# A change to a kernel

A Trainium2 kernel in raw Bass. Each change is traced through the code before it is run; then its result is given, and at the end why.

## The inputs

From the reference program:

~~~python
kernel_name = 'mk_adaln_attn_ffn_d1_seqx_r4_553b1d'
~~~

The reference program's inputs, by name, type and shape:

~~~text
x: float32 [8, 512, 256]
cond_1024: float32 [8, 256]
L0_cond_Wx: float32 [256, 256]
L0_cond_Wh: float32 [256, 256]
L0_cond_b: float32 [256]
L0_attn_A_log: float32 [64]
L0_attn_D: float32 [256]
L0_attn_C_re: float32 [256, 64]
L0_attn_C_im: float32 [256, 64]
L0_attn_log_dt: float32 [256]
L0_cond2_W_f: float32 [256, 256]
L0_cond2_b_f: float32 [256]
L0_cond2_W_i: float32 [256, 256]
L0_cond2_b_i: float32 [256]
L0_cond2_W_h: float32 [256, 256]
L0_cond2_b_h: float32 [256]
L0_ffn_router_w: float32 [256, 16]
L0_ffn_router_b: float32 [16]
L0_ffn_w_gate: float32 [16, 256, 352]
L0_ffn_w_up: float32 [16, 256, 352]
L0_ffn_w_down: float32 [16, 352, 256]
L0_ffn_sw_gate: float32 [256, 352]
L0_ffn_sw_up: float32 [256, 352]
L0_ffn_sw_down: float32 [352, 256]
~~~

## The kernel

This version passes the check below. Parts that the changes do not touch are left out, as marked.

~~~python
from contextlib import ExitStack
import concourse.bass as bass
from concourse import mybir
F32 = mybir.dt.float32
I32 = mybir.dt.int32
BF16 = mybir.dt.bfloat16
F32R = mybir.dt.float32r
ACT = mybir.ActivationFunctionType
ALU = mybir.AluOpType
AX = mybir.AxisListType
P = 128
B, S, D = 8, 512, 256
C = D // P
TB = S // P
R = B * TB
Q = 32
J = P // Q
W = D // J
FILL = 256
G = 8
NST = 64
NH = NST // Q
NG = D // J
CG = 4
NCH = NG // CG
F = 352
FT = [(0, 128), (128, 128), (256, 96)]
NE, K = 16, 2
# ... lines 29 to 31 left out
DX = D + 1
# ... lines 33 to 40 left out
TURNS = [[(0, t, 6, t) for t in range(4)], [(1, t, 7, t) for t in range(4)], [(c, 4, 6, c) for c in range(2)]]
EARLY = 2
def build(nc, x_tok, x_steps, h0_rec, h0_gate, wx_d, wh_d, b_rec_d, a_bc_d, a_q_d, dt_bc_d, dt_q_d, c_q_d, d_k_d,
# ... lines 44 to 48 left out
    with ExitStack() as ctx:
        def sb(name, shape, dt=F32):
            return ctx.enter_context(nc.sbuf_tensor(name, shape, dt))
        def sem(name):
            return ctx.enter_context(nc.semaphore(name))
        xtok = sb("xtok", [P, R, D])
        wx = sb("wx", [P, C, D])
        wh = sb("wh", [P, C, D])
        brow = sb("brow", [1, D])
        h0r = sb("h0r", [P, C, B])
# ... lines 59 to 64 left out
        d_k = sb("d_k", [P, NCH])
# ... lines 66 to 69 left out
        rw = sb("rw", [P, C, NE])
        rb = sb("rb", [P, NE])
        ident = sb("ident", [P, P])
        consts = sb("consts", [P, 8])
        iota_t = sb("iota_t", [P, P])
        tri = sb("tri", [P, 2, P])
# ... lines 76 to 81 left out
        xst = sb("xst", [P, 2, C, G, B])
        zt = sb("zt", [P, 2, W])
        hring = sb("hring", [P, 2 * G, C, B])
        shared = ExitStack()
        big = shared.enter_context(nc.sbuf_tensor("big", [P, R * D], F32))
        uT = big[:, :].rearrange("p (k t b) -> p k t b", k=C, b=B)
        hidT = big[:, :].rearrange("p (c r t) -> p c r t", c=C, t=P)
        tok = shared.enter_context(nc.sbuf_tensor("tok", [P, R * DX], F32))
        u_tok = tok[:, 0:R * D].rearrange("p (g j r) -> p g j r", j=J, r=R)
        hid_tok = tok[:, :].rearrange("p (r d) -> p r d", d=DX)
        mid = shared.enter_context(nc.sbuf_tensor("mid", [P, R * D], F32))
# ... lines 93 to 107 left out
        qx = part(6144, [2, CG * NH, P])
# ... lines 109 to 111 left out
        ysb = part(10240, [2, CG, P])
        ctmp = part(11264, [CG * NH, B])
        cblk = part(11328, [CG, NH, J])
        ksb = part(11392, [P])
        gbuf = part(0, [2, 8, 512])
        rt = part(0, [14, R * NE])
        sm = part(7168, [16, R])
        idx = arena[:, 7680:7680 + 4 * R].bitcast(I32).rearrange("p (k r) -> p k r", k=4)
        wt = part(7808, [2, R])
        lgT = part(8000, [2, 512])
        swg = part(9100, [C, F])
# ... lines 123 to 130 stand in the diff
        yo = arena[:, 0:2560].rearrange("p (z t d) -> p z t d", z=2, t=CT)
        ew = arena[:, 2560:2560 + 2 * EW].rearrange("p (z w) -> p z w", z=2)
        back = (big[:, :].rearrange("p (r d) -> p r d", d=D), tok[:, 0:R * D].rearrange("p (r d) -> p r d", d=D))
        shared.close()
        def place(name, shape, dt=F32R):
            return ctx.enter_context(nc.sbuf_tensor(name, shape, dt))
# ... lines 137 to 149 left out
        gate_of = lambda w: w[:, 0:C * F].rearrange("p (c f) -> p c f", c=C)
        up_of = lambda w: w[:, C * F:2 * C * F].rearrange("p (c f) -> p c f", c=C)
# ... lines 152 to 164 stand in the diff
        s_xs = [sem("s_xs0"), sem("s_xs1")]
        s_kst = sem("s_kst")
# ... lines 167 to 173 left out
        loads = ((wx, wx_d), (brow, b_rec_d), (tri, tri_d), (wh, wh_d), (h0r, h0_rec), (a_q, a_q_d), (dt_q, dt_q_d), (a_bc, a_bc_d),
                 (dt_bc, dt_bc_d), (c_q, c_q_d), (d_k, d_k_d), (consts, consts_d), (iota_t, iota_t_d))
# ... lines 176 to 181 stand in the diff
                sp.dma_start(xst[:, z], x_steps[z]).then_inc(s_xs[z], 16)
            for dst, src in loads:
# ... lines 184 to 187 left out
            kv = k_pad[:, P:2 * P].rearrange("(c q j) t -> j c q t", c=J, j=CG)
            def ahead(i, z):
                sp.wait_ge(s_xdone, 2 * i + z + 1)
                sp.dma_start(xst[:, z], x_steps[bass.ds(2 * i + 2 + z, 1)].rearrange("o p k t b -> (o p) k t b")).then_inc(s_xs[z], 16)
            with sp.Fori(0, NCH) as i:
                for z in range(2):
                    ahead(i, z)
                sp.wait_ge(s_kev, i + 1)
                for j in range(CG):
                    sp.dma_start(kv[j, :, bass.ds(i, 1)].rearrange("c q t -> (c q) t"), ksb[Q * j:Q * j + J]).then_inc(s_kst, 16)
                sp.dma_start(results[bass.ds(i * (K * N // NCH), K * N // NCH)].rearrange("(p t d) c -> p t (d c)", p=P, d=2), zero[:].unsqueeze(1).to_broadcast([P, K * N // NCH // P // 2, 2 * D])).then_inc(s_yz, 16)
            with sp.Fori(NCH, NCH + PIECES) as i:
                for z in range(2):
                    ahead(i, z)
                sp.dma_start(xtok[:, bass.ds(i * (R // PIECES) - NCH * (R // PIECES), R // PIECES)], x_tok[:, bass.ds(i * (R // PIECES) - NCH * (R // PIECES), R // PIECES)]).then_inc(s_x, 16)
# ... lines 203 to 207 left out
            sp.wait_ge(s_kst, 16 + 16 * CG * NCH)
            kt = bass.AP(k_pad.tensor, 1, [[1, P], [2 * P * NG, J], [2 * P, NG], [1, P]])
            def toeplitz(z, chunk):
                for g in range(CG):
                    sp.dma_start(tp[:, z, g, :, 0:P], kt[:, :, bass.ds(chunk * CG + g, 1), :].rearrange("p j o t -> p j (o t)")).then_inc(s_t0[z], 16)
# ... lines 213 to 216 left out
            with sp.Fori(1, NCH // 2) as i:
                for z in range(2):
                    sp.wait_ge(s_tmm, 2 * i + z - 1)
                    toeplitz(z, 2 * i + z)
            if stage == 1:
                sp.wait_ge(s_x1, NCH)
                sp.dma_start(out, xtok[:]).then_inc(s_out, 16)
                sp.wait_ge(s_out, 16)
                return
            if stage == 2:
                sp.wait_ge(s_hid, 2 * B)
                sp.dma_start(out.rearrange("p r d -> p (r d)"), big[:]).then_inc(s_out, 16)
                sp.wait_ge(s_out, 16)
                return
            sp.wait_ge(s_x1, NCH)
            sp.dma_start(swg, sh_gate).then_inc(s_sw, 16)
            sp.dma_start(swu, sh_up).then_inc(s_sw, 16)
            sp.dma_start(swd, sh_down).then_inc(s_sw, 16)
            def weights(z, e):
                sp.dma_start(gate_of(ew[:, z]), ex_gate[bass.ds(e, 1)].rearrange("o p c f -> (o p) c f")).then_inc(s_ew[z], 16)
                sp.dma_start(up_of(ew[:, z]), ex_up[bass.ds(e, 1)].rearrange("o p c f -> (o p) c f")).then_inc(s_ew[z], 16)
                sp.dma_start(down_of(ew[:, z]), ex_down[bass.ds(e, 1)].rearrange("o p c f -> (o p) c f")).then_inc(s_ew[z], 16)
            def inputs(z, e):
                sp.dma_start(xg[:, z], slots_in[bass.ds(e * CAP, CAP)].rearrange("(t p) d -> p t d", p=P)).then_inc(s_xg[z], 16)
# ... lines 241 to 253 left out
            for z in range(2):
                sp.wait_ge(s_yst[z], 8 * CT * NE)
            sp.wait_ge(s_edn, CT * NE)
# ... lines 257 to 259 left out
            for g in range(R // BACK):
                sp.wait_ge(s_comb, K * BACK * (g + 1))
                sp.dma_start(out[:, BACK * g:BACK * g + BACK], xtok[:, BACK * g:BACK * g + BACK]).then_inc(s_out, 16)
            sp.wait_ge(s_out, 16 * (R // BACK))
        @block.gpsimd
        def _(pool):
# ... lines 266 to 268 left out
            def decay_args(z, chunk, done):
                d = dta_q[:, bass.ds(CG * chunk, CG), :].rearrange("p g h -> p (g h)")
                pool.tensor_tensor(qx[:, z], d.unsqueeze(2).to_broadcast([P, CG * NH, P]), iota_t[:].unsqueeze(1).to_broadcast([P, CG * NH, P]), ALU.mult).then_inc(done, 1)
            def power_args(z, chunk):
                pool.tensor_tensor(tp[:, z, :, :, P:P + NST].rearrange("p g j n -> p (g j) n"), dt_bc[:, bass.ds(CG * chunk, CG), :].rearrange("p g j -> p (g j)").unsqueeze(2).to_broadcast([P, CG * J, NST]),
                                   a_bc[:].unsqueeze(1).to_broadcast([P, CG * J, NST]), ALU.mult).then_inc(s_pa, 1)
# ... lines 275 to 281 left out
            pool.wait_ge(s_kmm, NCH)
# ... lines 283 to 287 left out
            def conv_args(s, z):
                pool.wait_ge(s_zero, 1)
                pool.wait_ge(s_tmm, s + 1)
                power_args(z, s + 2)
                pool.wait_ge(s_zero, 1)
                pool.wait_ge(s_qmm, 2 * s + 2)
# ... lines 294 to 299 left out
            def gate_products(n, b, z):
# ... lines 301 to 304 left out
                pool.tensor_tensor(v(4), v(0), v(2), ALU.mult).then_inc(s_ap, 1)
# ... lines 306 to 308 left out
                pool.tensor_tensor(v(5), v(1), v(2), ALU.mult).then_inc(s_ip, 1)
# ... lines 310 to 312 left out
                pool.tensor_tensor(v(5), v(5), v(3), ALU.mult).then_inc(s_new, 1)
# ... lines 314 to 317 left out
            def scaled_new(n, z):
# ... lines 319 to 321 left out
                pool.tensor_tensor(gbuf[:, z, 5], gbuf[:, z, 5], gbuf[:, z, 7], ALU.mult).then_inc(s_w, 1)
            def hidden_sum(n, b, z):
                pool.wait_ge(s_zero, 1)
                pool.wait_ge(s_cs, n + 1)
                pool.tensor_tensor(hidT[:, z, bass.ds(TB * b, TB), :].rearrange("p r t -> p (r t)"), gbuf[:, z, 7], gbuf[:, z, 6], ALU.add).then_inc(s_hid, 1)
# ... lines 327 to 331 left out
            hidden_sum(2 * B - 2, B - 1, 0)
            scaled_new(2 * B - 1, 1)
# ... lines 334 to 351 stand in the diff
            for k in range(K):
                if k >= 1:
                    pool.wait_ge(s_sc, 16 * R * k)
                pool.tensor_copy(hid_tok[:, :, D], rows_to[:, k]).then_inc(s_rows, 1)
                pool.wait_ge(s_rows, k + 1)
                for r in range(R):
                    pool.indirect_dma_start(out=slots_in[:, :], out_offset=bass.IndirectOffsetOnAxis(ap=idx[:, k, r:r + 1], axis=0),
                                            in_=hid_tok[:, r, :], in_offset=None, bounds_check=NE * CAP - 1, oob_is_err=False).then_inc(s_sc, 16)
            def weights_lo(i, z, wait):
                pool.wait_ge(s_zero, 1)
                pool.wait_ge(s_whi, 2 * i + z + 1)
                if wait:
# ... lines 364 to 379 left out
            pool.wait_ge(s_smm, 3 * B)
            pool.wait_ge(s_yz, 16 * NCH)
            weights_lo(0, 0, False)
            for e in range(NE):
                expert(e // 2, e % 2, e < 2, e + 1 < NE)
        @block.tensor
        def _(pe):
            pe.wait_ge(s_ps0, 1)
            pe.wait_ge(s_zero, 1)
            zero16 = zero[:].bitcast(BF16)
            def keep_up(columns):
                nc.tensor.matmul(ps[:, 6, 0:columns], zero16[:, 0:P], zero16[:, 0:columns], start=True, stop=True)
# ... lines 392 to 406 stand in the diff
                keep_up(512)
            pe.wait_ge(s_const, LOADED)
            pe.wait_ge(s_xs[0], 16)
            for t in range(G):
                last = xpart(0, t)
            last.then_inc(s_xdone, 1)
# ... lines 413 to 422 stand in the diff
                        if t == 0:
                            pe.wait_ge(s_xs[1 - bank], 16 * i + 16 + 16 * bank)
                        last = xpart(1 - bank, t)
                        if t == G - 1:
                            last.then_inc(s_xdone, 1)
                    if kernel and n == 11:
                        pe.wait_ge(s_ps0, 1)
# ... lines 430 to 434 left out
            with pe.Fori(0, NCH) as i:
                for bank in range(2):
                    steps(i, bank, True, True)
            with pe.Fori(NCH, IT - 1) as i:
                for bank in range(2):
                    steps(i, bank, True, False)
            for bank in range(2):
                steps(IT - 1, bank, bank == 0, False)
            pe.wait_ge(s_hist, 2 * IT)
            pe.wait_ge(s_late, LATE)
            n = 0
            for tb in range(TB):
# ... lines 447 to 453 stand in the diff
                        n += 1
            def own_block(s, z, wait):
                pe.wait_ge(s_ust, s + 1)
                pe.wait_ge(s_pe, s + 1)
                pe.wait_ge(s_t0[z], 8 * CG * (s - z) + 16 * CG)
                for g in range(CG):
                    if wait and g % 2 == 0:
                        pe.wait_ge(s_y, 2 * s - 3 + g // 2)
                    o = (g % 2) * (P + NST)
# ... lines 463 to 467 left out
                last.then_inc(s_tmm, 1)
                keep_up(128)
            def carried(s, z):
                pe.wait_ge(s_ps0, 1)
                pe.wait_ge(s_xc, s + 1)
                pe.wait_ge(s_qe, s + 1)
                for g in range(CG):
# ... lines 475 to 479 left out
                    if g % 2 == 1:
                        last.then_inc(s_qmm, 1)
                    keep_up(128)
            def by_time(s, z, wait):
                pe.wait_ge(s_y, 2 * s + 2)
                if wait:
                    pe.wait_ge(s_x1, s - 1)
                for g in range(CG):
                    last = nc.tensor.transpose(ps[:, 4 + z, g * P:(g + 1) * P], ysb[:, z, g], ident[:])
# ... lines 489 to 495 stand in the diff
            for s in (2, 3):
                own_block(s, s % 2, True)
                carried(s - 1, 1 - s % 2)
                by_time(s - 2, s % 2, False)
            with pe.Fori(2, NCH // 2) as i:
# ... lines 501 to 509 left out
            def x1_turned(b):
                for c in range(C):
                    if b >= 4:
                        pe.wait_ge(s_hev, 2 * (b - 4) + c + 1)
# ... lines 514 to 518 left out
            def hid_turned(b):
                pe.wait_ge(s_hid, 2 * b + 2)
                for c in range(C):
                    if b + 3 < B:
                        pe.wait_ge(s_x1ev, 2 * (b + 3) + c + 1)
                    else:
                        pe.wait_ge(s_hev, 2 * (b - 1) + c + 1)
                    for tb in range(TB):
                        last = nc.tensor.transpose(ps[:, 6 + c, tb * P:(tb + 1) * P], hidT[:, c, 4 * b + tb, :], ident[:])
                    last.then_inc(s_htr, 1)
            pe.wait_ge(s_x1, NCH)
            x1_turned(0)
            for b in range(B):
# ... lines 532 to 534 left out
                for z in range(2):
                    if b >= 1:
                        pe.wait_ge(s_fic, 3 * (2 * b + z) - 3)
                    for q in range(3):
                        for c in range(C):
                            last = nc.tensor.matmul(ps[:, 3 * z + q, :], gw[:, q, c, z * P:(z + 1) * P], x1T[:, c, 4 * b:4 * b + 4, :].rearrange("p r t -> p (r t)"), start=c == 0, stop=c == C - 1)
# ... lines 541 to 585 stand in the diff
                    if u == 2:
                        pe.wait_ge(s_xev, 6 * i + 3 * z + 1)
                    for c, t, bank, at in TURNS[u]:
                        last = nc.tensor.transpose(ps[:, bank, at * P:(at + 1) * P], xg[:, z, t, c * P:(c + 1) * P], ident[:])
                    last.then_inc(s_xtr, 1)
            def expert(i, z, first, more):
                pe.wait_ge(s_xev, 6 * i + 3 * z + 3)
                pe.wait_ge(s_wlo, 2 * i + z + 1)
                for m in range(6):
                    hf, f = m // 3, m % 3
                    f0, fw = FT[f]
# ... lines 597 to 625 left out
        def _(act):
            act.preload_act_table(ACT.Tanh)
# ... lines 628 to 630 left out
            nc.scalar.activation(dt_bc[:], dt_bc[:], ACT.Exp).then_inc(s_dtm, 1)
            nc.scalar.activation(dt_q[:], dt_q[:], ACT.Exp).then_inc(s_dtm, 1)
            act.wait_ge(s_dta, 1)
# ... lines 634 to 641 stand in the diff
                        last = nc.scalar.activation(qx[:, 0, n - 2], qx[:, 0, n - 2], ACT.Exp, scale=-1.0)
                        if n == 1 + CG * NH:
                            last.then_inc(s_kqe, 1)
            with act.Fori(0, NCH) as i:
# ... lines 646 to 677 stand in the diff
            def x1_out(b):
                for c in range(C):
                    act.wait_ge(s_zero, 1)
                    act.wait_ge(s_x1tr, 2 * b + c + 1)
                    nc.scalar.activation(x1T[:, c, bass.ds(TB * b, TB), :], ps[:, 6 + c, :].rearrange("p (r t) -> p r t", r=TB), ACT.Copy).then_inc(s_x1ev, 1)
            def gates(n, z, wait):
                act.wait_ge(s_gmm, n + 1)
                if wait:
# ... lines 686 to 688 left out
            def hid_out(b):
                for c in range(C):
                    act.wait_ge(s_zero, 1)
                    act.wait_ge(s_htr, 2 * b + c + 1)
                    nc.scalar.activation(hid_tok[:, bass.ds(TB * b, TB), c * P:(c + 1) * P], ps[:, 6 + c, :].rearrange("p (r d) -> p r d", r=TB), ACT.Copy).then_inc(s_hev, 1)
# ... lines 694 to 703 left out
                    gates(2 * b + z, z, True)
                hid_out(b - 2)
# ... lines 706 to 730 stand in the diff
                for p in parts:
                    at = (gate_of, up_of, down_of)[p]
                    last = nc.scalar.activation(at(ew_hi[:, z]), at(ew[:, z]), ACT.Copy)
                if 2 in parts:
                    last.then_inc(s_whi, 1)
            def inputs_hi(i, z, units):
                for u in units:
                    act.wait_ge(s_xtr, 6 * i + 3 * z + u + 1)
                    c, t, bank, at = TURNS[u][0]
# ... lines 740 to 745 left out
            def expert(i, z, first, more):
                def product_hi(m):
                    hf, f = m // 3, m % 3
                    fw = FT[f][1]
                    act.wait_ge(s_eact, 12 * i + 6 * z + m + 1)
                    nc.scalar.activation(eact_hi[0:fw, f, hf * HALF:(hf + 1) * HALF], eprod[0:fw, m % 2], ACT.Copy).then_inc(s_ehi, 1)
                def results_out(t):
# ... lines 753 to 755 left out
                    nc.scalar.activation(yo[:, z, t], ps[:, 4 + (z + t) % 2, 0:D], ACT.Copy).then_inc(s_eev, 1)
                for m in range(6):
                    fw = FT[m % 3][1]
# ... lines 759 to 761 left out
                    nc.scalar.activation(esil[0:fw, m % 2], ps[0:fw, m % 2, 0:HALF], ACT.Silu).then_inc(s_esil, 1)
# ... lines 763 to 778 left out
            with act.Fori(1, NE // 2 - 1) as i:
                for z in range(2):
                    expert(i, z, False, True)
            for z in range(2):
                expert(NE // 2 - 1, z, False, z == 0)
        @block.vector
        def _(dve):
            chain = [0]
            def link(ins):
# ... lines 788 to 797 stand in the diff
                c = c_q[:, bass.ds(CG * i, CG), :].rearrange("p g h -> p (g h)")
                nc.vector.tensor_tensor(cblk.rearrange("p g h j -> p (g h) j"), c.unsqueeze(2).to_broadcast([P, CG * NH, J]), consts[:, 0:J].unsqueeze(1).to_broadcast([P, CG * NH, J]), ALU.mult).then_inc(s_kc, 1)
# ... lines 800 to 815 stand in the diff
                    if n == G:
                        keep(i, 0)
# ... lines 818 to 821 left out
                keep(i, 1)
            with dve.Fori(0, NCH) as i:
# ... lines 824 to 839 stand in the diff
                dve.wait_ge(s_tmm, chunk + 1)
                for hb in range(2):
                    last = nc.vector.transpose(stt[:, z].rearrange("p (hb gn) r -> p hb (gn r)", hb=2)[:, hb].rearrange("p (g n) -> p g n", g=2),
                                               ps[:, 2 * z + hb, 0:2 * (P + NST)].rearrange("p (g t) -> p g t", g=2)[:, :, P:P + NST])
                link(last)
                sv = stt[:, z].rearrange("p n (b t) -> p n b t", t=TB)
                lv = lam[:, bass.ds(CG * chunk, CG), :].rearrange("p g h -> p (g h)").unsqueeze(2).to_broadcast([P, CG * NH, B])
                for tb in range(1, TB - 1):
                    link(nc.vector.tensor_tensor(ctmp, sv[:, :, :, tb - 1], lv, ALU.mult))
                    link(nc.vector.tensor_tensor(sv[:, :, :, tb], sv[:, :, :, tb], ctmp, ALU.add))
                cv = c_q[:, bass.ds(CG * chunk, CG), :].rearrange("p g h -> p (g h)").unsqueeze(2).unsqueeze(3).to_broadcast([P, CG * NH, B, TB - 1])
                nc.vector.tensor_tensor(xc[:, z].rearrange("p n (b t) -> p n b t", t=TB)[:, :, :, 1:TB], sv[:, :, :, 0:TB - 1], cv, ALU.mult).then_inc(s_xc, 1)
            def add_x(chunk, z):
                dve.wait_ge(s_ytr, chunk + 1)
                for j in range(J):
# ... lines 855 to 861 stand in the diff
            for z in range(2):
                states(z, z)
# ... lines 864 to 867 left out
            with dve.Fori(1, NCH // 2 - 1) as i:
# ... lines 869 to 882 left out
            def sums(n, z):
                dve.wait_ge(s_w, n + 1)
                nc.vector.tensor_tensor_scan(gbuf[:, z, 7], gbuf[:, z, 5], zeros, 0.0, ALU.add, ALU.add).then_inc(s_cs, 1)
# ... lines 886 to 890 left out
            def products(n, b, z):
# ... lines 892 to 894 left out
                nc.vector.tensor_tensor_scan(v(7)[:, ::-1], v(4)[:, ::-1], zeros, 1.0, ALU.mult, ALU.add).then_inc(s_q, 1)
# ... lines 896 to 913 left out
            def shared_sum(b):
                dve.wait_ge(s_sdn, b + 1)
                dve.wait_ge(s_hadd, 2 * b + 2)
# ... lines 917 to 923 left out
            dve.wait_ge(s_ltr, 1)
# ... lines 925 to 944 left out
            nc.vector.tensor_tensor(v(9), v(4), v(5), ALU.add).then_inc(s_cnt, 1)
# ... lines 946 to 967 left out
            for b in range(1, B):
                if b >= EARLY:
                    for f, (f0, fw) in enumerate(FT):
                        nf = 3 * b + f
                        dve.wait_ge(s_ssil, nf + 1)
                        dve.wait_ge(s_sdn, b)
                        nc.vector.tensor_tensor(sact3[0:fw, f], ssil[0:fw, nf % 2], ps[0:fw, 2 + nf % 2, :], ALU.mult).then_inc(s_sact, 1)
                shared_sum(b)
            def inputs_lo(i, z):
                for u, tiles in enumerate(TURNS):
                    dve.wait_ge(s_xhi, 6 * i + 3 * z + u + 1)
                    c, t, bank, at = tiles[0]
# ... lines 980 to 986 left out
            def expert(i, z, first, more):
                def product_lo(m):
                    hf, f = m // 3, m % 3
                    fw = FT[f][1]
                    dve.wait_ge(s_ehi, 12 * i + 6 * z + m + 1)
                    at = slice(hf * HALF, (hf + 1) * HALF)
                    nc.vector.tensor_tensor(eact_lo[0:fw, f, at], eprod[0:fw, m % 2], eact_hi[0:fw, f, at].bitcast(F32), ALU.subtract).then_inc(s_elo, 1)
                for m in range(6):
                    fw = FT[m % 3][1]
# ... lines 996 to 998 left out
                    nc.vector.tensor_tensor(eprod[0:fw, m % 2], esil[0:fw, m % 2], ps[0:fw, 2 + m % 2, 0:HALF], ALU.mult).then_inc(s_eact, 1)
# ... lines 1000 to 1012 left out
            for g in range(R // BACK):
                dve.wait_ge(s_back[g], 16 * K)
                for k in range(K):
                    for r in range(BACK * g, BACK * g + BACK):
                        if k >= 1:
                            dve.wait_ge(s_comb, K * BACK * g + (k - 1) * BACK + r % BACK + 1)
                        nc.vector.scalar_tensor_tensor(xtok[:, r], back[k][:, r], wt[:, k, r:r + 1], xtok[:, r], ALU.mult, ALU.add).then_inc(s_comb, 1)
STAGE = 0
def kernel(x, cond_1024, L0_cond_Wx, L0_cond_Wh, L0_cond_b, L0_attn_A_log, L0_attn_D, L0_attn_C_re, L0_attn_C_im,
# ... lines 1022 to 1039 left out
    d_k = np.zeros((J, Q, NCH), f32)
# ... lines 1041 to 1047 left out
    tri = np.stack([np.triu(np.ones((P, P)), 1), np.ones((P, P))], 1).astype(f32)
# ... lines 1049 to 1089 left out
~~~

## The check

Each version is built for the chip and then run in the instruction-level simulator with its race detector on. The run must end, and the outputs must be finite and agree with the reference within bounds. A version can fail by a data race, a semaphore race, a deadlock, NaN or inf, wrong values, a read of memory that it has not written, or a refusal by the build. The simulator fills memory that was never written with NaN and refuses most reads of bytes that still belong to an earlier tile.

## Change 1, to the kernel above

~~~diff
--- before.py
+++ after.py
@@ -123,8 +123,9 @@
         swu = part(9804, [C, F])
         swd = part(10508, [3, D])
         sact3 = mid[:, 6416:7952].rearrange("p (f t) -> p f t", f=3)
-        sup = mid[:, 3840:4864].rearrange("p (z t) -> p z t", z=2)
         ssil = part(8000, [2, 512])
+        early_sil = mid[:, 0:1536].rearrange("p (z t) -> p z t", z=3)
+        early_up = mid[:, 2576:4112].rearrange("p (z t) -> p z t", z=3)
         xg = mid[:, 0:XG].rearrange("p (z t d) -> p z t d", z=2, t=CT)
         esil = mid[:, 5136:5776].rearrange("p (z t) -> p z t", z=2)
         eprod = mid[:, 5776:6416].rearrange("p (z t) -> p z t", z=2)
@@ -152,13 +153,13 @@
         down_of = lambda w: w[:, 2 * C * F:EW].rearrange("p (f d) -> p f d", f=3)
         ps = ctx.enter_context(nc.psum_tensor("ps", [P, 8, 512], F32))
         names = """s_const s_x s_ps0 s_zero s_dtm s_dta s_lam s_kq s_kqe s_kc s_kmm s_kev s_sum s_zt s_h s_xdone s_hist
-            s_utr s_uev s_ust s_pa s_pe s_qa s_qe s_tmm s_st s_xc s_qmm s_y s_ytr s_x1 s_c s_out
+            s_utr s_uev s_uea s_ust s_pa s_pe s_qa s_qe s_tmm s_st s_xc s_qmm s_y s_ytr s_x1 s_c s_out
             s_x1tr s_x1ev s_gmm s_fic s_r s_ap s_ip s_new s_q s_w s_cs s_hid s_htr s_hev s_hadd s_lg s_lge s_ltr s_z s_e s_cnt s_rank s_idx
             s_sw s_smm s_ssil s_sact s_sdn s_sacc s_sc s_zf
             s_yz s_rows s_dest s_xtr s_xhi s_xev s_whi s_wlo s_emm s_esil s_eact s_ehi s_elo s_edn s_eev s_comb""".split()
         sems = {n: sem(n) for n in names}
         (s_const, s_x, s_ps0, s_zero, s_dtm, s_dta, s_lam, s_kq, s_kqe, s_kc, s_kmm, s_kev, s_sum, s_zt, s_h, s_xdone, s_hist,
-         s_utr, s_uev, s_ust, s_pa, s_pe, s_qa, s_qe, s_tmm, s_st, s_xc, s_qmm, s_y, s_ytr, s_x1, s_c, s_out,
+         s_utr, s_uev, s_uea, s_ust, s_pa, s_pe, s_qa, s_qe, s_tmm, s_st, s_xc, s_qmm, s_y, s_ytr, s_x1, s_c, s_out,
          s_x1tr, s_x1ev, s_gmm, s_fic, s_r, s_ap, s_ip, s_new, s_q, s_w, s_cs, s_hid, s_htr, s_hev, s_hadd, s_lg, s_lge, s_ltr, s_z, s_e, s_cnt, s_rank, s_idx,
          s_sw, s_smm, s_ssil, s_sact, s_sdn, s_sacc, s_sc, s_zf,
          s_yz, s_rows, s_dest, s_xtr, s_xhi, s_xev, s_whi, s_wlo, s_emm, s_esil, s_eact, s_ehi, s_elo, s_edn, s_eev, s_comb) = [sems[n] for n in names]
@@ -176,6 +177,16 @@
         late = ((ident, ident_d), (h0g, h0_gate), (gw, gate_w), (gb, gate_b), (rw, router_w), (rb, router_b),
                 (resets, resets_d), (iota_e, iota_e_d), (rows_to, rows_to_d))
         LOADED, LATE = 16 * len(loads), 16 * len(late)
+        def sums_at(group, t):
+            return ps[:, 2 * group + t % 2, t // 2 * W:(t // 2 + 1) * W]
+        def u_out(engine, copy, half, done):
+            for n in range(half, 2 * C * TB, 2):
+                tb, k, bq = n // (2 * C), n // 2 % C, n % 2
+                engine.wait_ge(s_utr, n + 1)
+                for j in range(J):
+                    last = copy(u_tok[:, Q * k:Q * k + Q, j, :].rearrange("p g (b t) -> p g b t", t=TB)[:, :, 4 * bq:4 * bq + 4, tb],
+                                ps[:, 2 + n % 4, :].rearrange("p (b j g) -> p j g b", b=4, j=J)[:, j])
+                last.then_inc(done, 1)
         @block.sync
         def _(sp):
             for z in range(2):
@@ -334,18 +345,23 @@
             hidden_sum(2 * B - 1, B - 1, 1)
             if stage == 2:
                 return
-            for n in range(2 * B):
-                b, c = n // 2, n % 2
-                pool.wait_ge(s_hev, n + 1)
-                pool.tensor_tensor(xtok[:, 4 * b:4 * b + 4, c * P:(c + 1) * P], xtok[:, 4 * b:4 * b + 4, c * P:(c + 1) * P],
-                                   hid_tok[:, 4 * b:4 * b + 4, c * P:(c + 1) * P], ALU.add).then_inc(s_hadd, 1)
-            for b in range(EARLY):
+            def add_hidden(b):
+                for c in range(C):
+                    pool.wait_ge(s_hev, 2 * b + c + 1)
+                    pool.tensor_tensor(xtok[:, 4 * b:4 * b + 4, c * P:(c + 1) * P], xtok[:, 4 * b:4 * b + 4, c * P:(c + 1) * P],
+                                       hid_tok[:, 4 * b:4 * b + 4, c * P:(c + 1) * P], ALU.add).then_inc(s_hadd, 1)
+            def early_products(b):
                 for f, (f0, fw) in enumerate(FT):
-                    nf = 3 * b + f
-                    pool.wait_ge(s_ssil, nf + 1)
+                    pool.wait_ge(s_ssil, 3 * b + f + 1)
                     if b >= 1:
                         pool.wait_ge(s_sdn, b)
-                    pool.tensor_tensor(sact3[0:fw, f], ssil[0:fw, nf % 2], sup[0:fw, nf % 2], ALU.mult).then_inc(s_sact, 1)
+                    pool.tensor_tensor(sact3[0:fw, f], early_sil[0:fw, f], early_up[0:fw, f], ALU.mult).then_inc(s_sact, 1)
+            early_products(0)
+            for b in range(B // 2):
+                add_hidden(b)
+            early_products(1)
+            for b in range(B // 2, B):
+                add_hidden(b)
             pool.wait_ge(s_zf, 16 * NE)
             pool.wait_ge(s_idx, 1)
             pool.wait_ge(s_late, LATE)
@@ -392,15 +408,15 @@
             def kernel_sums():
                 for h in range(NH):
                     for j in range(CG):
-                        last = nc.tensor.matmul(ps[Q * j:Q * j + J, 2, 0:P], cblk[:, j, h], qx[:, 0, NH * j + h], start=h == 0, stop=h == NH - 1, tile_position=(0, Q * j))
+                        last = nc.tensor.matmul(ps[Q * j:Q * j + J, 4, 0:P], cblk[:, j, h], qx[:, 0, NH * j + h], start=h == 0, stop=h == NH - 1, tile_position=(0, Q * j))
                 last.then_inc(s_kmm, 1)
             def xpart(bank, t):
                 for k in range(C):
                     for j in range(J):
-                        nc.tensor.matmul(ps[Q * j:Q * j + B, bank, t * W:(t + 1) * W], xst[:, bank, k, t], wx[:, k, j * W:(j + 1) * W],
-                                         start=t == 0 and k == 0, stop=False, skip_group_check=True, tile_position=(0, Q * j))
+                        nc.tensor.matmul(sums_at(bank, t)[Q * j:Q * j + B], xst[:, bank, k, t], wx[:, k, j * W:(j + 1) * W],
+                                         start=t < 2 and k == 0, stop=False, skip_group_check=True, tile_position=(0, Q * j))
                 for j in range(J):
-                    last = nc.tensor.matmul(ps[Q * j:Q * j + B, bank, t * W:(t + 1) * W], tri[0:1, 1, 0:B], brow[:, j * W:(j + 1) * W],
+                    last = nc.tensor.matmul(sums_at(bank, t)[Q * j:Q * j + B], tri[0:1, 1, 0:B], brow[:, j * W:(j + 1) * W],
                                             start=False, stop=False, skip_group_check=True, tile_position=(0, Q * j))
                 return last
             for _ in range(WARM):
@@ -413,10 +429,10 @@
             def steps(i, bank, more, kernel):
                 for t in range(G):
                     n = bank * G + t
-                    pe.wait_ge(s_h, 2 * G * i + n + 1)
                     for k in range(C):
+                        pe.wait_ge(s_h, 4 * G * i + 2 * n + k + 1)
                         for j in range(J):
-                            last = nc.tensor.matmul(ps[Q * j:Q * j + B, bank, t * W:(t + 1) * W], hring[:, (n - 1) % (2 * G), k], wh[:, k, j * W:(j + 1) * W],
+                            last = nc.tensor.matmul(sums_at(bank, t)[Q * j:Q * j + B], hring[:, (n - 1) % (2 * G), k], wh[:, k, j * W:(j + 1) * W],
                                                     start=False, stop=True, skip_group_check=True, tile_position=(0, Q * j))
                     last.then_inc(s_sum, 1)
                     if more:
@@ -447,7 +463,7 @@
                 for k in range(C):
                     for bq in range(2):
                         if n >= 4:
-                            pe.wait_ge(s_uev, n - 3)
+                            pe.wait_ge((s_uev, s_uea)[n % 2], (n - 4) // 2 + 1)
                         for b in range(4):
                             last = nc.tensor.transpose(ps[:, 2 + n % 4, b * P:(b + 1) * P], uT[:, k, S - (tb + 1) * P:S - tb * P, 4 * bq + b], ident[:])
                         last.then_inc(s_utr, 1)
@@ -489,7 +505,8 @@
                 last.then_inc(s_ytr, 1)
                 for _ in range(2):
                     keep_up(512)
-            pe.wait_ge(s_uev, 16)
+            pe.wait_ge(s_uev, 8)
+            pe.wait_ge(s_uea, 8)
             own_block(0, 0, False)
             own_block(1, 1, False)
             carried(0, 0)
@@ -541,45 +558,56 @@
                     last.then_inc(s_gmm, 1)
                 if b >= 2:
                     hid_turned(b - 2)
-            hid_turned(B - 2)
-            hid_turned(B - 1)
             if stage == 2:
                 return
             pe.wait_ge(s_fic, 6 * B)
-            for b in range(B):
-                for c in range(C):
-                    last = nc.tensor.matmul(ps[Q * (b % J):Q * (b % J) + NE, b // J, :].rearrange("p (r t) -> p r t", r=TB), rw[:, c], hidT[:, c, 4 * b:4 * b + 4, :],
-                                            start=c == 0, stop=c == C - 1, tile_position=(0, Q * (b % J)))
-            last.then_inc(s_lg, 1)
-            pe.wait_ge(s_lge, 1)
-            pe.wait_ge(s_hev, 2 * B)
-            for q in range(2):
-                for tb in range(TB):
-                    last = nc.tensor.transpose(ps[:, 6 + q, tb * P:(tb + 1) * P], lgT[:, q, tb * P:(tb + 1) * P], ident[:])
-            last.then_inc(s_ltr, 1)
             pe.wait_ge(s_sw, 48)
-            nf = 0
-            for b in range(B):
-                for f, (f0, fw) in enumerate(FT):
-                    if nf >= 2:
-                        pe.wait_ge(s_sact, nf - 1)
-                    for h, w in enumerate((swg, swu)):
-                        for c in range(C):
-                            last = nc.tensor.matmul(ps[0:fw, 2 * h + nf % 2, :], w[:, c, f0:f0 + fw], hidT[:, c, 4 * b:4 * b + 4, :].rearrange("p r t -> p (r t)"), start=c == 0, stop=c == C - 1)
-                    last.then_inc(s_smm, 1)
-                    nf += 1
-                pe.wait_ge(s_sact, nf)
+            def shared_gate_up(b, f, gate, up):
+                f0, fw = FT[f]
+                for w, bank in ((swg, gate), (swu, up)):
+                    for c in range(C):
+                        last = nc.tensor.matmul(ps[0:fw, bank, :], w[:, c, f0:f0 + fw], hidT[:, c, 4 * b:4 * b + 4, :].rearrange("p r t -> p (r t)"), start=c == 0, stop=c == C - 1)
+                last.then_inc(s_smm, 1)
+            def shared_down(b):
+                pe.wait_ge(s_sact, 3 * b + 3)
                 if b >= 1:
                     pe.wait_ge(s_sacc, b)
                 for tb in range(TB):
                     for f, (f0, fw) in enumerate(FT):
                         last = nc.tensor.matmul(ps[:, 4 + tb // 2, (tb % 2) * D:(tb % 2 + 1) * D], sact3[0:fw, f, tb * P:(tb + 1) * P], swd[0:fw, f], start=f == 0, stop=f == 2)
                 last.then_inc(s_sdn, 1)
-                if b == 0:
+            for f in range(3):
+                shared_gate_up(0, f, *((0, 2), (1, 3), (4, 5))[f])
+            hid_turned(B - 2)
+            hid_turned(B - 1)
+            pe.wait_ge(s_hev, 2 * B)
+            for b in range(B):
+                for c in range(C):
+                    last = nc.tensor.matmul(ps[Q * (b % J):Q * (b % J) + NE, 6 + b // J, :].rearrange("p (r t) -> p r t", r=TB), rw[:, c], hidT[:, c, 4 * b:4 * b + 4, :],
+                                            start=c == 0, stop=c == C - 1, tile_position=(0, Q * (b % J)))
+            last.then_inc(s_lg, 1)
+            pe.wait_ge(s_lge, 1)
+            for q in range(2):
+                for tb in range(TB):
+                    last = nc.tensor.transpose(ps[:, 6 + q, tb * P:(tb + 1) * P], lgT[:, q, tb * P:(tb + 1) * P], ident[:])
+            last.then_inc(s_ltr, 1)
+            for b in range(B):
+                if b >= 1:
+                    for f in range(3):
+                        nf = 3 * b + f
+                        if b < EARLY:
+                            pe.wait_ge(s_ssil, nf - 1)
+                        else:
+                            pe.wait_ge(s_sact, nf - 1)
+                        shared_gate_up(b, f, nf % 2, 2 + nf % 2)
+                if b == 1:
                     pe.wait_ge(s_cnt, 1)
                     for h in range(2):
                         last = nc.tensor.matmul(ps[:, 6 + h, :], tri[:, h], rt[:, 9], start=True, stop=True)
                     last.then_inc(s_rank, 1)
+                if b == 0:
+                    pe.wait_ge(s_ssil, 3)
+                shared_down(b)
             def inputs_turned(i, z, units):
                 pe.wait_ge(s_xg[z], 16 * i + 16)
                 for u in units:
@@ -634,8 +662,9 @@
             nc.scalar.activation(lam[:], dta_q[:], ACT.Exp, scale=-float(P)).then_inc(s_lam, 1)
             def steps(i, kernel):
                 for n in range(2 * G):
-                    act.wait_ge(s_zt, 2 * G * i + n + 1)
-                    nc.scalar.activation(hring[:, n], zt[:, n % 2].rearrange("p (k q) -> p k q", k=C)[:, :, 0:B], ACT.Tanh).then_inc(s_h, 1)
+                    for k in range(C):
+                        act.wait_ge(s_zt, 4 * G * i + 2 * n + k + 1)
+                        nc.scalar.activation(hring[:, n, k], zt[:, n % 2, k * Q:k * Q + B], ACT.Tanh).then_inc(s_h, 1)
                     if kernel and 2 <= n < 2 + CG * NH:
                         if n == 2:
                             act.wait_ge(s_kq, i + 1)
@@ -646,32 +675,35 @@
                 steps(i, True)
             with act.Fori(NCH, S // G // 2) as i:
                 steps(i, False)
+            u_out(act, lambda to, v: nc.scalar.activation(to, v, ACT.Copy), 1, s_uea)
             def powers(s, z):
                 act.wait_ge(s_pa, s + 1)
                 nc.scalar.activation(tp[:, z, :, :, P:P + NST], tp[:, z, :, :, P:P + NST], ACT.Exp, scale=consts[:, 4:5]).then_inc(s_pe, 1)
             def decays(s, z):
                 act.wait_ge(s_qa, s + 1)
                 nc.scalar.activation(qx[:, z], qx[:, z], ACT.Exp, scale=-1.0).then_inc(s_qe, 1)
-            def sums_out(s, z, wait):
-                if wait:
+            def sums_out(s, z, hb, wait):
+                if wait and hb == 0:
                     act.wait_ge(s_ytr, s - 1)
-                for hb in range(2):
-                    act.wait_ge(s_qmm, 2 * s + hb + 1)
-                    nc.scalar.activation(ysb[:, z, 2 * hb:2 * hb + 2], ps[:, 2 * z + hb, 0:2 * (P + NST)].rearrange("p (g t) -> p g t", g=2)[:, :, 0:P], ACT.Copy).then_inc(s_y, 1)
+                act.wait_ge(s_qmm, 2 * s + hb + 1)
+                nc.scalar.activation(ysb[:, z, 2 * hb:2 * hb + 2], ps[:, 2 * z + hb, 0:2 * (P + NST)].rearrange("p (g t) -> p g t", g=2)[:, :, 0:P], ACT.Copy).then_inc(s_y, 1)
             for z in range(2):
                 powers(z, z)
                 decays(z, z)
             for s in range(2):
-                sums_out(s, s, False)
+                sums_out(s, s, 0, False)
                 powers(s + 2, s)
+                sums_out(s, s, 1, False)
                 decays(s + 2, s)
             with act.Fori(1, NCH // 2 - 1) as i:
                 for z in range(2):
-                    sums_out(2 * i + z, z, True)
+                    sums_out(2 * i + z, z, 0, True)
                     powers(2 * i + z + 2, z)
+                    sums_out(2 * i + z, z, 1, True)
                     decays(2 * i + z + 2, z)
             for z in range(2):
-                sums_out(NCH - 2 + z, z, True)
+                for hb in range(2):
+                    sums_out(NCH - 2 + z, z, hb, True)
             if stage == 1:
                 return
             act.preload_act_table(ACT.Sigmoid)
@@ -706,25 +738,32 @@
             for z in range(2):
                 gates(2 * B - 2 + z, z, True)
             hid_out(B - 3)
+            if stage == 2:
+                return
+            def shared_silu(nf):
+                fw = FT[nf % 3][1]
+                act.wait_ge(s_smm, nf + 1)
+                if nf >= 3 * EARLY:
+                    act.wait_ge(s_sact, nf - 1)
+                    nc.scalar.activation(ssil[0:fw, nf % 2], ps[0:fw, nf % 2, :], ACT.Silu).then_inc(s_ssil, 1)
+                    return
+                if nf >= 3:
+                    act.wait_ge(s_sact, nf - 2)
+                gate, up = ((0, 2), (1, 3), (4, 5))[nf] if nf < 3 else (nf % 2, 2 + nf % 2)
+                nc.scalar.activation(early_sil[0:fw, nf % 3], ps[0:fw, gate, :], ACT.Silu)
+                nc.scalar.activation(early_up[0:fw, nf % 3], ps[0:fw, up, :], ACT.Copy).then_inc(s_ssil, 1)
+            for nf in range(3):
+                shared_silu(nf)
             hid_out(B - 2)
             hid_out(B - 1)
-            if stage == 2:
-                return
             act.wait_ge(s_lg, 1)
             act.wait_ge(s_hid, 2 * B)
-            nc.scalar.activation(lgT, ps[:, 0:2, :], ACT.Copy).then_inc(s_lge, 1)
+            nc.scalar.activation(lgT, ps[:, 6:8, :], ACT.Copy).then_inc(s_lge, 1)
             act.wait_ge(s_z, 1)
             nc.scalar.activation(rt[:, 1], rt[:, 1], ACT.Exp).then_inc(s_e, 1)
             act.preload_act_table(ACT.Silu)
-            for nf in range(3 * B):
-                fw = FT[nf % 3][1]
-                act.wait_ge(s_smm, nf + 1)
-                if nf >= 2:
-                    act.wait_ge(s_sact, nf - 1)
-                silu = nc.scalar.activation(ssil[0:fw, nf % 2], ps[0:fw, nf % 2, :], ACT.Silu)
-                if nf < 3 * EARLY:
-                    silu = nc.scalar.activation(sup[0:fw, nf % 2], ps[0:fw, 2 + nf % 2, :], ACT.Copy)
-                silu.then_inc(s_ssil, 1)
+            for nf in range(3, 3 * B):
+                shared_silu(nf)
             def weights_hi(i, z, parts):
                 if 0 in parts:
                     act.wait_ge(s_ew[z], 48 * i + 48)
@@ -788,10 +827,10 @@
                 ins.then_inc(s_c, 1)
                 chain[0] = chain[0] + 1
                 dve.wait_ge(s_c, chain[0])
-            nc.vector.memset(ps[:, 0:4], 0.0).then_inc(s_ps0, 1)
+            nc.vector.memset(ps[:, 0:5], 0.0).then_inc(s_ps0, 1)
             dve.wait_ge(s_const, LOADED)
             nc.vector.memset(xc[:], 0.0)
-            nc.vector.tensor_copy(hring[:, 2 * G - 1], h0r[:]).then_inc(s_h, 1)
+            nc.vector.tensor_copy(hring[:, 2 * G - 1], h0r[:]).then_inc(s_h, 2)
             dve.wait_ge(s_dtm, 4)
             nc.vector.tensor_tensor(dta_q[:], dt_q[:].unsqueeze(2).to_broadcast([P, NG, NH]), a_q[:].unsqueeze(1).to_broadcast([P, NG, NH]), ALU.mult).then_inc(s_dta, 1)
             def kernel_states(i):
@@ -800,16 +839,17 @@
             def kernel_out(i):
                 dve.wait_ge(s_kmm, i + 1)
                 dve.wait_ge(s_kst, 16 * CG * i + 16)
-                nc.vector.tensor_scalar(ksb[:, 1:P], ps[:, 2, 1:P], 1.0, None, ALU.mult)
-                nc.vector.tensor_tensor(ksb[:, 0:1], ps[:, 2, 0:1], d_k[:, bass.ds(i, 1)], ALU.add).then_inc(s_kev, 1)
+                nc.vector.tensor_scalar(ksb[:, 1:P], ps[:, 4, 1:P], 1.0, None, ALU.mult)
+                nc.vector.tensor_tensor(ksb[:, 0:1], ps[:, 4, 0:1], d_k[:, bass.ds(i, 1)], ALU.add).then_inc(s_kev, 1)
             IT = S // G // 2
             def keep(i, half):
-                dve.wait_ge(s_h, 2 * G * i + G * half + G + 1)
+                dve.wait_ge(s_h, 4 * G * i + 2 * G * half + 2 * G + 2)
                 nc.vector.tensor_scalar(uT[:, :, bass.ds(i * (-2 * G) + (S - G - G * half), G), :], hring[:, G * half:G * half + G][:, ::-1].rearrange("p t k b -> p k t b"), 1.0, None, ALU.mult).then_inc(s_hist, 1)
             def turn(i, n):
                 dve.wait_ge(s_sum, 2 * G * i + n + 1)
                 bank, t = n // G, n % G
-                nc.vector.transpose(zt[:, n % 2], ps[:, bank, t * W:(t + 1) * W]).then_inc(s_zt, 1)
+                for k in range(C):
+                    nc.vector.transpose(zt[:, n % 2, k * Q:(k + 1) * Q], sums_at(bank, t)[:, k * Q:(k + 1) * Q]).then_inc(s_zt, 1)
             def steps(i, kernel):
                 for n in range(2 * G):
                     turn(i, n)
@@ -824,16 +864,7 @@
                 steps(i, True)
             with dve.Fori(NCH, IT) as i:
                 steps(i, False)
-            n = 0
-            for tb in range(TB):
-                for k in range(C):
-                    for bq in range(2):
-                        dve.wait_ge(s_utr, n + 1)
-                        for j in range(J):
-                            last = nc.vector.tensor_copy(u_tok[:, Q * k:Q * k + Q, j, :].rearrange("p g (b t) -> p g b t", t=TB)[:, :, 4 * bq:4 * bq + 4, tb],
-                                                         ps[:, 2 + n % 4, :].rearrange("p (b j g) -> p j g b", b=4, j=J)[:, j])
-                        last.then_inc(s_uev, 1)
-                        n += 1
+            u_out(dve, lambda to, v: nc.vector.tensor_copy(to, v), 0, s_uev)
             def states(z, chunk):
                 nc.vector.tensor_scalar(ust[:, z].rearrange("p g j r -> p (g j r)"), u_tok[:, bass.ds(CG * chunk, CG)].rearrange("p g j r -> p (g j r)"), 1.0, None, ALU.mult).then_inc(s_ust, 1)
             def carry(chunk, z):
@@ -855,7 +886,8 @@
                     xv = xtok[:, :, bass.ds(NG * j + CG * chunk, CG)].rearrange("p r g -> p g r")
                     last = nc.vector.tensor_tensor(xv, ps[:, 4 + z, :].rearrange("p (g j r) -> p j g r", g=CG, j=J)[:, j], xv, ALU.add)
                 last.then_inc(s_x1, 1)
-            dve.wait_ge(s_uev, 16)
+            dve.wait_ge(s_uev, 8)
+            dve.wait_ge(s_uea, 8)
             dve.wait_ge(s_x, 16 * PIECES)
             PER = 5
             base = chain[0]
~~~

### Trace

1. The hunks in order.
- `sup` is removed; `early_sil = mid[0:1536]` and `early_up = mid[2576:4112]` are new, three slots of 512.
- New semaphore `s_uea`.
- `sums_at(group, t)` is bank `2*group + t%2`, columns `t//2*64`; `u_out` splits the 16 evacuations by parity of n.
- Pool: `early_products(0)`, `add_hidden` 0..3, `early_products(1)`, `add_hidden` 4..7.
- PE: `kernel_sums` goes to bank 4; `xpart` uses `sums_at` with `start=t < 2 and k == 0`.
- PE `steps`: one `s_h` wait per k, doubled counts.
- PE u-transposes wait on `s_uev`/`s_uea` by parity; final waits are 8 and 8.
- PE tail: three early `shared_gate_up` on banks (0,2),(1,3),(4,5); router logits go to banks 6,7; rank matmul at b==1.
- ACT: tanh per k; odd `u_out`; `sums_out` split by hb; `shared_silu`; `lgT` from banks 6:8.
- DVE: memset of banks 0:5; initial `s_h` +2; `kernel_out` from bank 4; `keep` count; transposes per k; even `u_out`; final waits.

2. Recurrence counts. `s_h` starts at 2 and gains 2 per step. At i=0, n=0, PE needs 1 and 2, met by the copy. At n=1, k=0 it needs 3, the tanh of `hring[:,0,0]`; k=1 needs 4. At i=1, n=0 it needs 33 and 34, the tanh pair of n=15. ACT waits `s_zt >= 32i+2n+k+1`, and DVE adds 2 per turn. `keep(0,0)` needs 18 = 2+16, `keep(0,1)` needs 34. Does the wait for 1, jumped by a single +2, become ambiguous? Only one increment can meet it, since the tanh increments depend on `s_sum` from that same step.

3. Recurrence banks. Step t of group g accumulates in bank 2g+t%2, columns up to 256. `xpart` starts at t=0 and t=1, one per bank and quadrant; t=2..7 find cleared bits and overwrite, the first idiom in the Trainium skill, "PSUM — Partial Sum Buffer". Can PE write a bank DVE is reading? Matmul n+1, k=0 starts after `zt` half 0 of n while DVE still reads half 1 of n, but it lands in the other parity bank. Matmul n+2 needs the tanh of n+1, so `turn(n)` is finished. `xpart(1-bank, 1)` rewrites the bank read by turn t=7 of the earlier group; it follows step t=0, k=1, which waited on that step's second tanh. `zt[:, n%2]` reuse: `turn(n+2)` needs `s_sum` of n+2, behind both tanh of n+1, after those of n. Partitions outside 32j..32j+8 are covered by the memset of 0:5, as is bank 4. Bank 4 is not otherwise used in the loop; `keep_up` uses 6.

4. u-transposes write banks 2..5. They follow `s_hist >= 2*IT`, whose last `keep` needs every tanh, hence every turn. For n=4, PE waits `s_uev >= 1` (n=0); n=5 waits `s_uea >= 1` (n=1); n=15 waits `s_uea >= 6` (n=11). DVE reads banks 2,4 and ACT banks 3,5, so they never share a bank. Their `u_tok` writes differ in bq = n%2, disjoint elements. Each semaphore totals 8, matching the final waits. ACT's `u_out` precedes `powers`; the transposes wait on neither `powers` nor `decays`, so no cycle forms.

5. `sums_out` reorder. `powers(s+2)` needs `s_pa`, from `power_args` behind `s_tmm >= s+1`, which PE gives before `carried(s)`. `s_y` order is unchanged. PE's `own_block(s+1)` precedes `carried(s)` and needs powers(s+1), issued after `sums_out(s-1, hb 0)`, whose `s_qmm` came earlier. `sums_out(s, hb 1)` needs only `carried(s)`. The exp in `powers` and the copy touch different buffers.

6. Early shared products. PE waits `s_fic >= 6B` before writing banks 0..5; the passing router matmuls relied on that wait for banks 0,1, and the count 3 per (b,z) covers q=0..2 of both z. `hidT` block 0 is ordered by `hid_turned(0)`'s `s_hid` wait. ACT's `shared_silu(0..2)` writes `early_sil`/`early_up` in `mid`, after `s_smm`, which follows all gate matmuls reading `x1T`. Which other tensors alias `mid[0:1536]` and `mid[2576:4112]` is in lines left out. `sact3` at 6416:7952 overlaps neither.

7. Is `s_sw >= 48` moved earlier a cycle? The DMAs follow only `s_x1 >= NCH`. `hid_turned(6)` now follows the early matmuls and waits `s_x1ev`/`s_hev >= 11,12`, from `hid_out(5)`, issued before `shared_silu`. `hid_turned(7)` needs `hid_out(6)`, after `shared_silu(2)`, whose `s_smm >= 3` is already given.

8. Pool. `early_products(0)` waits `s_ssil` 1..3 and reads rows 0:fw written by ACT; `s_ssil` is incremented on the second activation, a pattern kept from the removed code, on a FIFO queue. It precedes `add_hidden`, after the last `hidden_sum`. `early_products(1)` waits `s_ssil` 4..6 and `s_sdn >= 1`. `s_sdn = 1` comes from `shared_down(0)`, needing `s_sact >= 3` and `s_ssil >= 3` (banks 4,5 read). ACT nf=3,4,5 wait `s_sact` 1,2,3: slot reuse is closed by the Pool reads of b=0.

9. Cycle test at b=1. ACT does `lgT`, the exp behind `s_z`, then nf=3..5. PE nf=3 waits `s_ssil >= 2` (banks 1,3 last read at nf=1); nf=4 waits 3 (banks 0,2); nf=5 waits 4 (nf=3). PE then waits `s_cnt`. Does DVE reach `s_cnt` needing `s_hadd` of late blocks? `shared_sum(b)` needs `s_hadd >= 2b+2`; b=0,1 lie within `add_hidden` 0..3. Blocks 4..7 follow `early_products(1)`, which needs only PE nf=3..5 and ACT. Where `shared_sum(0)` stands against `s_cnt` is left out; `s_sdn = 1` arrives before PE's `s_cnt` wait in either order. `shared_down(1)` needs `s_sacc >= 1` and comes after `s_rank`, so a DVE wait on `s_rank` before `shared_sum(0)` is also met.

10. b>=2. PE nf=6 waits `s_sact >= 5`, implying silu nf=4 on banks 0,2; nf=7 waits 6, silu nf=5. `s_sact` has two producers: DVE nf=6 waits `s_sdn >= 2`, which follows `s_sact >= 6`, so increments stay ordered. `ssil` aliases `lgT` at 8000; its first write, nf=6, follows `s_smm >= 7`, after the `lgT` transposes on PE.

11. Banks 6,7. Router matmuls follow `s_hev >= 16`. They write partitions 32j..32j+16; the rest hold finite data from the full-partition `hid_turned` transposes, so the `lgT` copy reads written PSUM. Transposes into 6,7 wait `s_lge`. The rank matmul waits `s_cnt`, which follows DVE's `s_ltr` work. `xtok` blocks: Pool's add of block b precedes `shared_sum(b)` by `s_hadd`.

12. Weighing. Every printed count, bank reuse and wait cycle closes. The riskiest new accesses are ACT's writes to `early_sil`/`early_up`, closed against `x1T` by `act.wait_ge(s_smm, nf + 1)` behind `s_fic >= 6B`, with other aliases unprinted; next is the early write of banks 2..5. If a fault exists, a data race there would come first. The forecast is a pass.

Verdict before the run: it passes the check (chance of passing: 70 in 100).

### Result

The version passed the check.

## Why change 1 passed

A near version failed with a data race:

~~~text
PsumBankConflict: PSUM bank conflict (core 0): PE WRITE(ps) and the earlier DVE READ(ps) both use PSUM bank 0, partitions 0-31, and nothing orders them: the earlier instruction is DVE instruction #6 and engine PE is only synchronized with DVE instructions through #5.
Prior Instruction I-5825 : DVE StreamTranspose out=[dt.float32@zt_set+32:[[128, 128], [1, 32]]] in=[dt.float32@ps_set+32:[[4096, 128], [1, 32]]]  update:S[s_zt]++1
[cut]
~~~

From that version to this one (the hunks that bear on the fault; 2 others are left out):

~~~diff
--- before.py
+++ after.py
@@ -178,4 +178,6 @@
                 (resets, resets_d), (iota_e, iota_e_d), (rows_to, rows_to_d))
         LOADED, LATE = 16 * len(loads), 16 * len(late)
+        def sums_at(group, t):
+            return ps[:, 2 * group + t % 2, t // 2 * W:(t // 2 + 1) * W]
         def u_out(engine, copy, half, done):
             for n in range(half, 2 * C * TB, 2):
@@ -407,13 +409,13 @@
                 for h in range(NH):
                     for j in range(CG):
-                        last = nc.tensor.matmul(ps[Q * j:Q * j + J, 2, 0:P], cblk[:, j, h], qx[:, 0, NH * j + h], start=h == 0, stop=h == NH - 1, tile_position=(0, Q * j))
+                        last = nc.tensor.matmul(ps[Q * j:Q * j + J, 4, 0:P], cblk[:, j, h], qx[:, 0, NH * j + h], start=h == 0, stop=h == NH - 1, tile_position=(0, Q * j))
                 last.then_inc(s_kmm, 1)
             def xpart(bank, t):
                 for k in range(C):
                     for j in range(J):
-                        nc.tensor.matmul(ps[Q * j:Q * j + B, bank, t * W:(t + 1) * W], xst[:, bank, k, t], wx[:, k, j * W:(j + 1) * W],
-                                         start=t == 0 and k == 0, stop=False, skip_group_check=True, tile_position=(0, Q * j))
+                        nc.tensor.matmul(sums_at(bank, t)[Q * j:Q * j + B], xst[:, bank, k, t], wx[:, k, j * W:(j + 1) * W],
+                                         start=t < 2 and k == 0, stop=False, skip_group_check=True, tile_position=(0, Q * j))
                 for j in range(J):
-                    last = nc.tensor.matmul(ps[Q * j:Q * j + B, bank, t * W:(t + 1) * W], tri[0:1, 1, 0:B], brow[:, j * W:(j + 1) * W],
+                    last = nc.tensor.matmul(sums_at(bank, t)[Q * j:Q * j + B], tri[0:1, 1, 0:B], brow[:, j * W:(j + 1) * W],
                                             start=False, stop=False, skip_group_check=True, tile_position=(0, Q * j))
                 return last
@@ -431,5 +433,5 @@
                         pe.wait_ge(s_h, 4 * G * i + 2 * n + k + 1)
                         for j in range(J):
-                            last = nc.tensor.matmul(ps[Q * j:Q * j + B, bank, t * W:(t + 1) * W], hring[:, (n - 1) % (2 * G), k], wh[:, k, j * W:(j + 1) * W],
+                            last = nc.tensor.matmul(sums_at(bank, t)[Q * j:Q * j + B], hring[:, (n - 1) % (2 * G), k], wh[:, k, j * W:(j + 1) * W],
                                                     start=False, stop=True, skip_group_check=True, tile_position=(0, Q * j))
                     last.then_inc(s_sum, 1)
@@ -848,5 +850,5 @@
                 bank, t = n // G, n % G
                 for k in range(C):
-                    nc.vector.transpose(zt[:, n % 2, k * Q:(k + 1) * Q], ps[:, bank, t * W + k * Q:t * W + (k + 1) * Q]).then_inc(s_zt, 1)
+                    nc.vector.transpose(zt[:, n % 2, k * Q:(k + 1) * Q], sums_at(bank, t)[:, k * Q:(k + 1) * Q]).then_inc(s_zt, 1)
             def steps(i, kernel):
                 for n in range(2 * G):
~~~

The rule comes from the Trainium skill, "PSUM — Partial Sum Buffer", and the message applies it: two engines must not touch one bank and quadrant unordered, even at disjoint columns.

The change splits each recurrence step by k. `pe.wait_ge(s_h, 4 * G * i + 2 * n + k + 1)` lets step n=1, k=0 start at `s_h >= 3`, which proves only the first transpose of `turn(0, 0)`. The second may still be reading PSUM.

The near version kept all eight steps of a group in `ps[..., bank, t * W:(t + 1) * W]`. The message's prior instruction, I-5825, reads `ps_set+32` into `zt_set+32`, the k=1 transpose of t=0 in bank 0. The PE write is cut from the message; it is likely the t=1, k=0, j=0 matmul, at columns 64:128 of that bank. The original kernel used the same addressing, protected by one transpose and one tanh per step, so its single `s_h` wait covered the whole read.

Here `sums_at` returns bank `2 * group + t % 2`, so step 1 writes bank 1. Bank 0 is written again at n=2, k=0, behind `s_h >= 5`, hence `s_zt >= 3`, which covers both transposes of `turn(0, 0)`. `start=t < 2 and k == 0` opens each of the two banks once per quadrant. A run on the chip: not run.

The trace in hindsight. Step 3 decided it: the next matmul "lands in the other parity bank". Step 12 ranked `early_sil`/`early_up` riskiest, while the near version failed at step 3's access.

Step 7, "waits `s_x1ev`/`s_hev >= 11,12`": for b=6, `b + 3 < B` fails, so of these two it waits only on `s_hev`, at 11 and 12.

Step 9, "needs only PE nf=3..5 and ACT": `early_products(1)` also waits `s_sdn >= 1`, from `shared_down(0)`.

Step 6 says the other aliases of `mid[0:1536]` are in left-out lines, but the diff's context prints one, `xg = mid[:, 0:XG]`, which starts at the same column as `early_sil`; the trace never ordered the two.

Steps 6 (the increments of `s_fic`, the remaining aliases in `mid`), 9 (position of `shared_sum(0)`) and 11 (which DVE instructions read banks 6 and 7 between the `s_ltr` wait and the `s_cnt` increment, whose order is printed) rested on left-out lines. The pass settles those doubts for the simulator: no race and no deadlock.

To carry over. When a PSUM read is split into parts so that the next matmul may start after the first part, check which bank and quadrant that matmul writes: it must differ from the one the later parts still read, or the wait must cover all of them.
